# A change to a kernel

A Trainium2 kernel in raw Bass. Each change is traced through the code before it is run; then its result is given, and at the end why.

## The inputs

From the reference program:

~~~python
kernel_name = 'mk_decoder_preln_d2_seqx_r8_8f3ab1'
~~~

The reference program's inputs, by name, type and shape:

~~~text
x: float32 [32, 128, 128]
ctx_1024: float32 [32, 77, 128]
L0_attn_W_attn: float32 [128, 384]
L0_attn_b_attn: float32 [384]
L0_attn_W_proj: float32 [128, 128]
L0_attn_b_proj: float32 [128]
L0_xattn_ln1_w: float32 [128]
L0_xattn_ln1_b: float32 [128]
L0_xattn_ln2_w: float32 [128]
L0_xattn_ln2_b: float32 [128]
L0_xattn_Wq: float32 [128, 1024]
L0_xattn_Wkv: float32 [128, 2048]
L0_xattn_Wo: float32 [1024, 128]
L0_ffn_w_gate: float32 [384, 128]
L0_ffn_w_up: float32 [384, 128]
L0_ffn_w_down: float32 [128, 384]
L1_attn_w_qkv: float32 [384, 128]
L1_attn_w_out: float32 [128, 128]
L1_attn_b_out: float32 [128]
L1_xattn_Wq: float32 [128, 128]
L1_xattn_bq: float32 [128]
L1_xattn_Wkv: float32 [128, 256]
L1_xattn_bkv: float32 [256]
L1_xattn_Wproj: float32 [128, 128]
L1_xattn_bproj: float32 [128]
L1_ffn_gate_w: float32 [64, 128]
L1_ffn_gate_bias: float32 [64]
L1_ffn_eg_w: float32 [64, 64, 128]
L1_ffn_eu_w: float32 [64, 64, 128]
L1_ffn_ed_w: float32 [64, 128, 64]
L1_ffn_sg_w: float32 [128, 128]
L1_ffn_su_w: float32 [128, 128]
L1_ffn_sd_w: float32 [128, 128]
~~~

## The kernel

This version passes the check below. Parts that the changes do not touch are left out, as marked.

~~~python
from contextlib import ExitStack
import concourse.bass as bass
import numpy as np
from concourse import mybir
F32 = mybir.dt.float32
BF16 = mybir.dt.bfloat16
F32R = mybir.dt.float32r
I16 = mybir.dt.int16
I32 = mybir.dt.int32
U16 = mybir.dt.uint16
ALU = mybir.AluOpType
ACT = mybir.ActivationFunctionType
AX = mybir.AxisListType
B, T, C, L = 32, 128, 128, 77
H, D = 16, 8
HC, NC = 4, 4
XH, XD = 16, 64
XC = XH // 2
EPS = 1e-5
MASKED = -1e30
class Names:
    pass
def wait(engine, semaphore, value):
    if isinstance(semaphore, Count):
        semaphore, value = semaphore.semaphore, value + semaphore.before
    if not isinstance(value, int) or value > 0:
        engine.wait_ge(semaphore, value)
def exists(b):
    return not isinstance(b, int) or 0 <= b < B
def tok(t, b):
    if isinstance(b, int):
        return t[:, b * 128:(b + 1) * 128]
    return t[:, bass.ds(b * 128, 128)]
def one(t, b, p=128):
    if isinstance(b, int):
# ... lines 36 to 43 stand in the diff
        self.wq, self.wk, self.wv, self.wo = wq, wk, wv, wo
        self.bq, self.bk, self.bv, self.base = bq, bk, bv, base
        self.k_diag = self.q_pack = self.v_store = None
        self.q_rows = self.k_rows = self.ones = None
        self.s = self.earlier = self.later = None
# ... lines 49 to 67 left out
class Count:
    def __init__(self, semaphore, before):
        self.semaphore, self.before = semaphore, before
class AttentionSemaphores:
# ... lines 72 to 75 left out
    def __init__(self, sem, stage):
# ... lines 77 to 84 left out
        self.keys = count("keys", B)
# ... lines 86 to 96 left out
        self.scores_t = count("scores_t", NC * B)
# ... lines 98 to 107 left out
        self.updated = count("updated", B)
# ... lines 109 to 134 left out
    for src, rows, part in places:
# ... lines 136 to 142 left out
    at = 128 * (b % 2)
# ... lines 144 to 148 left out
def attention_tensor(pe, nc, m, a, tail=None, in_gap=None):
# ... lines 150 to 187 left out
        bank = m.score[c % 2][:, 0:HC * a.columns]
# ... lines 189 to 204 left out
        bank = m.flip[c % 2]
# ... lines 206 to 209 left out
    def weigh(a, b, u, c):
        s, j = a.s, NC * b + c
        wait(pe, s.selected if a.causal else s.exped, j + 1)
        if c == 0:
            wait(pe, s.sums_s, b)
            wait(pe, s.widened, b + 1)
        for h in range(HC):
            last = nc.tensor.matmul(m.mixed[ROWS * h:ROWS * h + ROWS, 128 * c:128 * c + 128],
                                    m.vx[0:a.keys, u % 2, HC * c + h, :], m.pt[0:a.keys, c, h, :],
                                    start=True, stop=True)
        last.then_inc(s.weighted.semaphore, 1)
# ... lines 221 to 233 left out
        before, front = place(a, b - 1), place(a, b - u % 2 + a.ahead)
# ... lines 235 to 282 left out
    def run():
        front(4, 0, 0)
        for b in range(2):
            for c in range(NC):
                scores(a, b, b, c)
            wait(pe, a.s.max_s, b)
            transpose_maxima(a, b, 6)
        front(6, 1, 2)
        scores(a, 2, 2, 0)
        scores_t(a, 0, 0, 0)
        over_sequences(body)
# ... lines 294 to 328 left out
    def copy_inputs(a, q):
        wait(act, a.s.transposed, q + 2)
        wait(act, a.s.valued, q)
        if a.cross:
            nc.scalar.copy(m.ct[:, 0:2 * a.columns].rearrange("p (k t) -> p k t", k=2),
                           m.asked[:, 0:256].rearrange("p (k t) -> p k t", k=2)[:, :, 0:a.columns])
        nc.scalar.copy(m.xt[:], m.front[:, 0:256]).then_inc(a.s.inputs_t.semaphore, 2)
# ... lines 336 to 373 left out
        before, front = place(a, b - 1), place(a, b - u % 2 + a.ahead)
# ... lines 375 to 401 left out
        root_scalar(act, nc, m, m.s, 7, at=EARLY)
# ... lines 403 to 409 left out
        root_scalar(act, nc, m, m.s, 8, at=REST)
# ... lines 411 to 439 left out
def attention_vector(dve, nc, m, a, link, rest_statistics=None, rest_variances=None, rest_norms=None, tail=None, in_gap=None):
# ... lines 441 to 522 left out
    def run(last_statistics):
        values(a, 4)
        normalise(a, 6)
        for c in range(NC):
            maxima(a, 0, c)
        last_statistics()
        dve.wait_ge(m.fs.measured, B)
        variances(nc, m, m.s, link, m.stats, at=REST)
        for c in range(NC):
            maxima(a, 1, c)
        norms(nc, m, m.s, link, 8, m.stats, m.rstd, m.shift, at=REST)
        values(a, 6)
        normalise(a, 8)
        maxima(a, 2, 0)
        over_sequences(body)
# ... lines 538 to 566 left out
def attention_pool(pool, nc, m, a, fill_later=None, tail=None):
# ... lines 568 to 581 left out
    def widen_values(a, b, u):
        wait(pool, a.s.values, b + 1)
        wait(pool, a.s.weighted, NC * (b - 1))
        nc.gpsimd.tensor_copy(m.vx[0:a.keys, u % 2, :, 0:D],
                              tok(a.v_store, b)[0:a.keys].rearrange("p (h d) -> p h d", d=D)).then_inc(a.s.widened.semaphore, 1)
# ... lines 587 to 591 left out
    def body(b, u):
# ... lines 593 to 606 left out
        if a.causal:
# ... lines 608 to 615 stand in the diff
        for q in range(0, a.ahead, 2):
# ... lines 617 to 622 left out
def attention_sync(sp, m, a, load_context=None, load_experts=None, load_more=None, load_slopes=None):
# ... lines 624 to 642 left out
    def load_pair(a, p):
        s = a.s
        wait(sp, s.packed, 96 * p + 96)
        wait(sp, s.scores_t, NC * 2 * (p - RING + 1))
        sp.dma_start(a.q_pack[0:DATA, p % RING, :, :, :].rearrange("r c k t -> r (c k t)").bitcast(F32),
                     a.q_rows[p % 2].rearrange("j r c t -> (j r) (c t)")).then_inc(s.loaded[p % SLOTS].semaphore, 16)
        for j in range(HC):
            sp.dma_start(a.k_diag[FED * j:FED * j + FED, p % RING, j, :, :].bitcast(F32), a.k_rows[p % 2, j])\
# ... lines 651 to 657 stand in the diff
            sp.wait_ge(m.s.zeros, 10)
        if a.paired:
# ... lines 660 to 676 left out
    def save_highs_first(q):
# ... lines 678 to 680 left out
        wait(sp, a.s.keys, q + 2)
# ... lines 682 to 693 left out
    elif a.earlier is None:
# ... lines 695 to 700 left out
# ... lines 701 to 713 stand in the diff
# ... lines 714 to 734 left out
        self.updated = sem(f"{stage}_updated")
# ... lines 736 to 749 left out
def after(p, v, n):
    return (p, v, n) if 0 <= n < STEPS else (p + 1, 1 - v, n - STEPS) if n >= STEPS else (p - 1, 1 - v, n + STEPS)
def wide_tensor(pe, nc, m, s, first):
    def in_parts(out, left_hi, left_lo, right_hi, right_lo, first=True, last=True):
# ... lines 754 to 768 left out
        for part in range(2):
# ... lines 770 to 792 left out
        for part in range(2):
# ... lines 794 to 798 left out
    def weigh(p, v, n):
        j, c, k = STEPS * p + n, n // 2, n % 2
        if n == 0:
            pe.wait_ge(s.contexts, 2 * p + 2)
        if k == 0:
            wait(pe, s.head_lows, XC * p + c - 1)
        pe.wait_ge(s.prob_lows, j + 1)
        for part in range(2):
            keys = slice(256 * part, 256 * part + 256)
            last = in_parts(m.mix[c % 2][:, 256 * k:256 * k + 256], m.kv_hi[:, v, k, part, :], m.kv_lo[:, v, k, part, :],
                            m.pwt_hi[:, k, keys], m.pwt_lo[:, k, keys], part == 0, part == 1)
        last.then_inc(s.weighted, 1)
    def project_out(p, v, c):
# ... lines 812 to 814 left out
        for h in range(2):
            last = in_parts(m.out[:, 0:256].rearrange("p (k t) -> p k t", k=2),
                            m.out_hi[:, 2 * c + h, :], m.out_lo[:, 2 * c + h, :],
                            m.us_hi[:, c % 2, :, h, :], m.us_lo[:, c % 2, :, h, :],
                            first=c == 0 and h == 0, last=c == XC - 1 and h == 1)
# ... lines 820 to 852 left out
    def tail(b, c):
        if (b, c) == (27, 1):
            pe.wait_ge(m.s.products_in, m.product_loads)
            wait(pe, first.keys, B)
        if 27 <= b <= 30 and c % 2 == 1:
            weight_products(2 * (b - 27) + c // 2)
        if (b, c) == (30, 1):
            pe.wait_ge(m.s.zeros, 5)
            wait(pe, first.max_s, B)
            transpose_inputs(0, 0, 0, 0)
        if (b, c) == (30, 3):
            pe.wait_ge(s.inputs_t, 1)
            transpose_inputs(0, 0, 1, 0)
        if (b, c) == (31, 1):
            pe.wait_ge(s.inputs_t, 2)
            ask(0, 0, 0)
        if (b, c) == (31, 3):
            scores(0, 0, 0)
            ask(0, 0, 1)
    def second_scores():
        scores(0, 0, 1)
    def run():
        pe.wait_ge(s.weight_lows, 8)
        pe.wait_ge(m.s.zeros, 6)
        over_pairs(body)
        weigh(PAIRS - 1, 1, STEPS - 1)
        project_out(PAIRS - 1, 1, XC - 1)
        transpose_output(PAIRS - 1, 0)
    return tail, second_scores, run
def wide_scalar(act, nc, m, s):
    def copy_inputs(p, v, k):
        act.wait_ge(s.transposed, 2 * p + k + 1)
        wait(act, s.scores, STEPS * (p - 1))
        nc.scalar.copy(m.kvt_hi[:, v, k, :], m.ask[:, 0:128])
        nc.scalar.copy(m.kvt[:, v, k, :], m.ask[:, 0:256]).then_inc(s.inputs_t, 1)
# ... lines 888 to 932 left out
    def tail(b, c):
        if c == 2 and 27 <= b <= 30:
            weight_highs(2 * (b - 27))
        if c == 0 and 28 <= b <= 31:
            weight_highs(2 * (b - 28) + 1)
        if (b, c) == (30, 2):
            copy_inputs(0, 0, 0)
        if (b, c) == (31, 0):
            copy_inputs(0, 0, 1)
    def first_exponentials(n):
        exponentials(0, 0, n)
    def run():
        over_pairs(body)
        copy_heads(PAIRS - 1, 1, XC - 1)
        copy_output(PAIRS - 1)
# ... lines 948 to 1051 left out
    def tail(b, c):
        step = NC * (b - 18) + c
        if 0 <= step < NORM_STEPS:
            wait(dve, first.measured, B // 2)
            norm_alone(nc, m, link, m.stats, m.rstd, m.shift, 128, FIRST, step)
        elif NORM_STEPS <= step < 2 * NORM_STEPS:
            dve.wait_ge(m.s.stats, B + B // 2)
            norm_alone(nc, m.c, link, m.cstats, m.crstd, m.cshift, L, FIRST, step - NORM_STEPS)
        elif 0 <= step - 2 * NORM_STEPS < RENORM_STEPS:
            renorm_alone(nc, m, link, FIRST, step - 2 * NORM_STEPS)
        if (b, c) == (26, 3):
            wait(dve, first.transposed, B)
            for i in range(4):
                normalise(0, i)
        if c == 2 and 27 <= b <= 30:
            weight_lows(2 * (b - 27))
        if c == 0 and 28 <= b <= 31:
            weight_lows(2 * (b - 28) + 1)
        if (b, c) == (30, 3):
            for i in range(4):
                normalise(1, i)
        if (b, c) == (31, 3):
            copy_queries(0, 0, 0)
# ... lines 1075 to 1077 left out
    def run():
        maxima(0, 0, 1)
        reciprocals(0, 0, 0)
        reciprocals(0, 0, 1)
        over_pairs(body)
        for e in range(2):
            extremes(PAIRS - 2, e)
        head_lows(PAIRS - 1, 1, XC - 1)
        update(PAIRS - 1)
        statistics(PAIRS - 1, 0)
        statistics(PAIRS - 1, 1)
        for e in range(2):
            extremes(PAIRS - 1, e)
        dve.wait_ge(s.measured, 2 * B)
# ... lines 1092 to 1132 left out
    def tail(b):
        if b == 27:
            wait(pool, first.packed, 48 * B)
            nc.gpsimd.memset(m.kv[:, :, :, 1, :], 0.0).then_inc(m.s.zeros, 1)
            pool.wait_ge(m.s.affine_in, 16 * 4)
        if b == 28:
            pool.wait_ge(m.s.zeros, 5)
            inputs(0, 0, 0)
        if b == 29:
            inputs(0, 0, 1)
        if b == 31:
            inputs(0, 0, 4)
    def run():
        wait(pool, first.scores_t, NC * B)
        inputs(0, 0, 2)
        inputs(0, 0, 3)
        wait(pool, first.weighted, NC * B)
        nc.gpsimd.memset(m.pw[:, :, :, KW:256], 0.0).then_inc(m.s.zeros, 1)
        probabilities(0, 0, 0)
        probabilities(0, 0, 1)
        over_pairs(body)
    return tail, run
FI, FT = 384, 3
GB = 4
G = B // GB
# ... lines 1158 to 1179 left out
        self.products = sem(f"{stage}_products")
        self.hidden = sem(f"{stage}_hidden")
        self.hidden_out = sem(f"{stage}_hidden_out")
        self.updated = sem(f"{stage}_updated")
# ... lines 1184 to 1187 left out
    w, at, count = (m.wug, 0, 2 * FT * C // QBLOCK) if n < 8 else (m.wdn, 24, FI // QBLOCK)
# ... lines 1189 to 1195 left out
        last = nc.vector.tensor_reduce(s, blocks, AX.X, ALU.max, apply_absolute_value=True)
    elif n % 8 == 1:
        last = nc.vector.tensor_scalar(s, s, 1.0 / WQMAX, 1e-12, ALU.mult, ALU.max)
    elif n % 8 == 2:
        last = nc.vector.reciprocal(r, s)
    elif n % 8 == 3:
        last = nc.vector.tensor_tensor(blocks, blocks, r.unsqueeze(2).broadcast_to(wide), ALU.mult)
    elif n % 8 == 4:
        last = nc.vector.tensor_scalar(flat, flat, MAGIC, None, ALU.add)
    elif n % 8 == 5:
        last = nc.vector.tensor_scalar(flat, flat, MAGIC, WQMAX, ALU.subtract, ALU.min)
    elif n % 8 == 6:
        last = nc.vector.tensor_scalar(flat, flat, -WQMAX - 1.0, None, ALU.max)
    else:
        last = nc.vector.tensor_tensor(blocks, blocks, s.unsqueeze(2).broadcast_to(wide), ALU.mult)
# ... lines 1211 to 1275 left out
    def hidden(n):
        dve.wait_ge(s.sums, n + 1)
        dve.wait_ge(s.ups, n + 1)
        nc.vector.scalar_tensor_tensor(block(m.gate, n), block(m.gate, n), MAGIC, block(m.up16, n),
                                       ALU.subtract, ALU.mult).then_inc(s.products, 1)
# ... lines 1281 to 1312 left out
def ffn_scalar(act, nc, m, s):
    col = lambda k: m.scal[:, k:k + 1]
    def copy_inputs(g):
        act.wait_ge(s.transposed, g + 1)
        wait(act, s.projected, 2 * FT * (g - 1))
        nc.scalar.activation(m.rqt[:, g % 2, :], m.bank[6][:], ACT.Identity, bias=m.magic[:, 1:2]).then_inc(s.rounded_t, 1)
# ... lines 1319 to 1333 left out
        nc.scalar.activation(block(m.up16, n), block(m.up, n), ACT.Identity, scale=col(FU)).then_inc(s.ups, 1)
# ... lines 1335 to 1367 left out
        last = fill(G + n)
# ... lines 1369 to 1373 left out
def ffn_tensor(pe, nc, m, s, opening):
# ... lines 1375 to 1379 left out
        last = nc.tensor.transpose(m.bank[2][:, t * 128:t * 128 + 128], m.wdn[:, t * 128:t * 128 + 128],
                                   m.ident[:])
# ... lines 1382 to 1402 left out
    def down(n):
        pe.wait_ge(s.hidden, n + 1)
        wait(pe, s.updated, n - 3)
# ... lines 1406 to 1414 left out
def ffn_pool(pool, nc, m, s):
    for n in range(5):
        pool.wait_ge(s.local_max, n + 1)
        nc.gpsimd.partition_all_reduce(m.gmax[:, n:n + 1], m.lmax[:, n:n + 1], 128,
# ... lines 1419 to 1424 stand in the diff
    def __init__(self, sem, stage):
# ... lines 1426 to 1433 stand in the diff
        self.shares = sem(f"{stage}_shares")
        self.gated = sem(f"{stage}_gated")
        self.upped = sem(f"{stage}_upped")
# ... lines 1437 to 1460 stand in the diff
        pe.wait_ge(m.s.route, ROUTE_STEPS * (g + 1))
# ... lines 1462 to 1493 stand in the diff
            last = nc.tensor.transpose(m.misc[:, q * 128:q * 128 + 128], m.yt[:, q * 128:q * 128 + 128],
                                       m.ident[:])
        last.then_inc(s.out_t, 1)
# ... lines 1497 to 1502 stand in the diff
            if k >= LAG:
                project_down(g, k - LAG)
            elif before:
                project_down(g - 1, k - LAG + NT)
            if k == 5 and before:
                transpose_output(g - 1)
            if k == 7 and after:
# ... lines 1510 to 1528 stand in the diff
        else:
# ... lines 1530 to 1536 stand in the diff
        transpose_output(G - 1)
    return tail, gap, run
def group_exists(g):
    return not isinstance(g, int) or 0 <= g < G
def over_groups(engine, body):
    body(0, 0)
    body(1, 1)
    with engine.Fori(1, G // 2 - 1) as i:
        body(2 * i, 0)
        body(2 * i + 1, 1)
# ... lines 1547 to 1556 stand in the diff
    def copy_shares(g):
# ... lines 1558 to 1574 stand in the diff
    def body(g, u):
        before, after = group_exists(g - 1), group_exists(g + 1)
# ... lines 1577 to 1589 stand in the diff
                copy_shares(g + 1)
    def first_exponentials():
        act.wait_ge(s.logits, 1)
# ... lines 1593 to 1599 stand in the diff
            copy_shares(0)
    def gap(n):
        if n == 0:
# ... lines 1603 to 1610 stand in the diff
def moe_vector(dve, nc, m, s, cross, link):
    def normalise(g):
        wait(dve, s.x_t, g)
        for q in range(GB):
            b = GB * g + q
# ... lines 1616 to 1624 stand in the diff
    def route(g, n):
        at = ROUTE_STEPS * g + n
# ... lines 1627 to 1674 left out
        elif n == 13:
            nc.vector.scalar_tensor_tensor(m.sp[:], m.sq[:], float(EK), m.se[:], ALU.is_le, ALU.mult)
            last = nc.vector.tensor_tensor(rows(m.sc, E), rows(m.ms, E), wide(m.ty[:], E), ALU.mult)
        elif n == 14:
            last = nc.vector.tensor_tensor(m.sq[:], m.sp[:], m.sa[:], ALU.add)
# ... lines 1680 to 1703 stand in the diff
            x = tok(m.x, GB * g + q)
            nc.vector.tensor_tensor(x, m.misc[:, q * 128:q * 128 + 128], x, ALU.add)\
                .then_inc(s.updated, 1)
# ... lines 1707 to 1723 stand in the diff
# ... lines 1724 to 1728 left out
    def tail(b, c):
        if 0 <= NC * (b - 23) + c < NORM_STEPS:
            wait(dve, cross.measured, 8)
            norm_alone(nc, m, link, m.stats, m.rstd, m.shift, 128, EARLY, NC * (b - 23) + c)
# ... lines 1733 to 1740 stand in the diff
            for n in range(2 * NC * (b - 29) + 2 * c, 2 * NC * (b - 29) + 2 * c + 2):
# ... lines 1742 to 1776 stand in the diff
        for k in range(2):
            sp.dma_start(m.share_rows[u].rearrange("e (p k t) -> k e p t", k=2, t=T)[k],
                         m.share_t[E * k:E * k + E, :]).then_inc(s.rows_saved, 16)
    def load_share(g, u, k):
        if k == 0:
            sp.wait_ge(s.rows_saved, 32 * g + 32)
        if isinstance(g, int) and g == 0 and k < SHARES:
            wait(sp, cross.scores_t, NC * (B - 4 if k < 2 else B - 2))
        wait(sp, s.hiddens, NT * g + k - SHARES + (k >= SHARES))
        pair = m.share_rows[u, 2 * k:2 * k + 2, :].rearrange("e t -> (e t)").unsqueeze(0).broadcast_to([64, 2 * 512])
        sp.dma_start(m.share_b[:, k % SHARES, :], pair).then_inc(s.share_in[k % SHARES], 16)
    def store(g):
        sp.wait_ge(s.updated, GB * g + GB)
        first = g * GB if isinstance(g, int) else None
        dst = out[first:first + GB] if isinstance(g, int) else out[bass.ds(g * GB, GB)]
        src = x_view[:, first:first + GB, :] if isinstance(g, int) else x_view[:, bass.ds(g * GB, GB), :]
        sp.dma_start(dst.rearrange("b t c -> t b c"), src).then_inc(m.s.stored, 16)
# ... lines 1794 to 1801 left out
class Chain:
    def __init__(self, dve, semaphore):
        self.dve, self.semaphore, self.count = dve, semaphore, 0
# ... lines 1805 to 1808 left out
def inverse_root(nc, m, s, link, n, value, out, p, at=slice(0, B)):
# ... lines 1810 to 1922 left out
def program(nc, io, out):
    arena = ExitStack()
    with arena:
        def sem(name):
            return arena.enter_context(nc.semaphore(name))
        def placer(stack):
            def sb(name, shape, dtype=F32):
                return stack.enter_context(nc.sbuf_tensor(name, shape, dtype))
            return sb
        x_parts = 4
        per = B // x_parts
        m = Names()
        sb = placer(arena)
# ... lines 1936 to 1957 left out
        m.causal = sb("causal", [128, HC * T], BF16)
# ... lines 1959 to 1963 left out
        with ExitStack() as part:
            over = placer(part)
            m.w0 = over("w0", [128, 3 * C])
# ... lines 1967 to 1973 stand in the diff
# ... lines 1974 to 2017 left out
        with ExitStack() as part:
# ... lines 2019 to 2026 stand in the diff
        with ExitStack() as part:
            over = placer(part)
            m.unused_front = over("unused_front", [128, NC * 2 * T])
            m.share_b = over("share_b", [128, SHARES, 512])
# ... lines 2031 to 2047 left out
        with ExitStack() as part:
            over = placer(part)
            m.g16 = over("g16", [128, 3, FT * QW], I16)
# ... lines 2051 to 2059 stand in the diff
        m.o = sb("o", [128, C])
        m.ot = sb("ot", [128, T])
        with ExitStack() as part:
            over = placer(part)
# ... lines 2064 to 2081 left out
            m.wdn_t = over("wdn_t", [128, FI])
# ... lines 2083 to 2102 stand in the diff
        m.k_lo = sb("k_lo", [128, 2 * T])
# ... lines 2104 to 2119 left out
        m.k_diag2 = sb("k_diag2", [128, RING, HC, NC, 2 * (L + L % 2)], F32R)
        m.bank = bank = [arena.enter_context(nc.psum_tensor(f"bank{i}", [128, 512], F32)) for i in range(8)]
# ... lines 2122 to 2129 stand in the diff
        m.s.masks = sem("all_masks")
# ... lines 2131 to 2135 left out
        m.s.wide_in = sem("all_wide_in")
# ... lines 2137 to 2141 left out
        m.s.chain = sem("all_chain")
# ... lines 2143 to 2150 stand in the diff
        m.fs = s2
# ... lines 2152 to 2168 stand in the diff
        attn1.later, cross.earlier = cross, attn1
        stages = (attn0, m.k_diag0, m.q_pack0, m.v_store0), (attn1, m.k_diag1, m.q_pack1, m.v_store1), \
                 (cross, m.k_diag2, m.q_pack2, m.v_store2)
# ... lines 2172 to 2200 left out
        with nc.Block() as block:
            @block.sync
            def _(sp):
# ... lines 2204 to 2209 left out
                def load_more(b):
# ... lines 2211 to 2214 left out
                    if b in (24, 25):
                        for dst, src in product_loads[2 * (b - 24):2 * (b - 24) + 2]:
                            sp.dma_start(dst, src).then_inc(m.s.products_in, 16)
                    if b == 26:
                        for dst, src in affine_loads:
                            sp.dma_start(dst, src).then_inc(m.s.affine_in, 16)
                    if b >= 27:
                        for dst, src in later_loads[4 * (b - 27):4 * (b - 27) + 4]:
                            sp.dma_start(dst, src).then_inc(m.s.wide_in, 16)
                load_x(0)
                sp.dma_start(alibi_rows, io["alibi_rows"]).then_inc(m.s.sloped, 16)
                sp.wait_ge(m.s.weights, m.weights_in)
                for k in range(1, x_parts):
# ... lines 2228 to 2237 stand in the diff
                def load_slopes():
# ... lines 2239 to 2243 left out
                def load_context(q):
                    v = q // 2 % 2
                    wait(sp, s4.transposed, q - 2)
                    sp.dma_start(m.cs[0:L, 2 * v:2 * v + 2, :], io["ctx_1024"][q:q + 2].rearrange("a t c -> t a c"))\
                        .then_inc(s4.copied[v], 16)
# ... lines 2249 to 2255 stand in the diff
            def _(pool):
# ... lines 2257 to 2265 left out
                def clear_values(before):
                    nc.gpsimd.memset(m.vx[:], 0.0).then_inc(m.s.zeros, 1)
                    pool.wait_ge(m.s.zeros, before + 1)
# ... lines 2269 to 2277 left out
                attention_pool(pool, nc, m, attn0, tail=tail)
                run_wide()
                pool.wait_ge(m.s.wide_in, m.wide_loads)
                ffn_pool(pool, nc, m, s2)
# ... lines 2282 to 2292 stand in the diff
                for dst, src in first_loads:
                    nc.scalar.dma_start(dst, src).then_inc(m.s.weights, 16)
                def fill_slot(u):
                    return nc.scalar.copy(m.k_diag0[:, u, :, :, :].rearrange("p h c t -> p (h c) t"),
# ... lines 2297 to 2315 left out
                tail, gap, run_experts = moe_scalar(act, nc, m, s5)
# ... lines 2317 to 2319 left out
            def _(dve):
# ... lines 2321 to 2353 left out
                tail, run_experts = moe_vector(dve, nc, m, s5, s4, link)
# ... lines 2355 to 2357 left out
            def _(pe):
                tail, second_scores, run_wide = wide_tensor(pe, nc, m, s1, s0)
                attention_tensor(pe, nc, m, attn0, tail, lambda n: second_scores() if n == 0 else None)
                run_wide()
                pe.wait_ge(m.s.wide_in, m.wide_loads)
# ... lines 2363 to 2369 stand in the diff
    eye = np.eye(128, dtype=np.float32)
    at = np.arange(T)
# ... lines 2372 to 2374 left out
    hidden = np.where(future, np.float32(MASKED), np.float32(0))
    causal = np.repeat(hidden[:, None, :], HC, 1)
# ... lines 2377 to 2391 left out
def layouts(w):
    place = np.arange(C)
    order = 32 * (place // HC % NC) + D * (place % HC) + place // (NC * HC)
# ... lines 2395 to 2399 left out
    def up(a, shared):
        pairs = a.reshape(E // 2, 2, 64, C).transpose(0, 2, 1, 3).reshape(E // 2, 128, C)
        return np.concatenate([pairs, shared[None]]).transpose(0, 2, 1)
    down = np.concatenate([w["L1_ffn_ed_w"].reshape(E // 2, 2, C, 64).transpose(0, 3, 1, 2).reshape(E // 2, 128, C),
# ... lines 2404 to 2410 stand in the diff
           "cross_wkv": packed(w["L1_xattn_Wkv"], (0,)),
           "wide_w": wide,
           "attn1_wqkv_t": packed(w["L1_attn_w_qkv"].T, (0, 1)), "attn1_wout_t": w["L1_attn_w_out"].T,
           "moe_gate_t": w["L1_ffn_gate_w"].T, "experts": experts}
# ... lines 2415 to 2418 left out
def kernel(**inputs):
# ... lines 2420 to 2427 left out
    io = {n[3:]: nc.dram_tensor(n, a.shape, mybir.dt.from_np(a.dtype), kind="ExternalInput").ap()
# ... lines 2429 to 2432 left out
~~~

## The check

Each version is built for the chip and then run in the instruction-level simulator with its race detector on. The run must end, and the outputs must be finite and agree with the reference within bounds. A version can fail by a data race, a semaphore race, a deadlock, NaN or inf, wrong values, a read of memory that it has not written, or a refusal by the build. The simulator fills memory that was never written with NaN and refuses most reads of bytes that still belong to an earlier tile. The race detector takes semaphore waits and drains, with what follows from them, as order. Queue order serves between TensorE's matmuls and transposes, except in the row-tile case below; on another engine it does not order a compute instruction's write after an earlier compute instruction's read, whatever the distance. It also counts as data races, when nothing orders them, two engines on one PSUM bank and 32-partition quadrant, reads included; two matmuls from different row tiles of one tiling mode into one bank and quadrant; and two Pool instructions in which different Q7 cores both read or both write the same 16 partitions, the cores being counted from each operand's start partition. A wait on an engine's compute instruction covers its earlier compute instructions. Most reads of SBUF or PSUM bytes last written under another tensor's name are refused, padding included.

## Change 1, to the kernel above

~~~diff
--- before.py
+++ after.py
@@ -36,8 +36,8 @@
         return t[0:p, b:b + 1]
     return t[0:p, bass.ds(b, 1)]
 class Attention:
-    def __init__(self, keys, cross, paired, first_value, split_weights, measures_context, causal, mask, wq, wk, wv, wo, bq, bk, bv, base):
-        self.keys, self.cross, self.first_value, self.split_weights = keys, cross, first_value, split_weights
+    def __init__(self, keys, cross, paired, first_value, measures_context, causal, mask, wq, wk, wv, wo, bq, bk, bv, base):
+        self.keys, self.cross, self.first_value = keys, cross, first_value
         self.paired, self.ahead = paired, 8 if paired else 6
         self.measures_context, self.causal, self.mask = measures_context, causal, mask
         self.columns = keys + keys % 2
@@ -608,8 +608,6 @@
             select(b, 3)
         if u % 2 == 1 and place(a, b + 1 + a.ahead):
             add_base(*place(a, b + 1 + a.ahead))
-        if a.split_weights:
-            split_experts(pool, nc, m, m.es, b, u % 2)
         if fill_later is not None:
             fill_later(b)
     if a.earlier is None:
@@ -651,7 +649,7 @@
                 .then_inc(s.loaded[p % SLOTS].semaphore, 16)
     def body(b, u):
         if load_experts is not None:
-            load_experts(b, u % 2)
+            load_experts(b)
         if load_more is not None:
             load_more(b)
         if a.later is not None and b == B - a.ahead - 4:
@@ -701,13 +699,6 @@
         save_queries(a, SLOTS)
         save_keys(a, SLOTS)
     over_sequences(body)
-def split_experts(pool, nc, m, s, k, u):
-    at = slice(k * 128, k * 128 + 128) if isinstance(k, int) else bass.ds(k * 128, 128)
-    pool.wait_ge(s.raw[u], 16 + 8 * (k - u))
-    nc.gpsimd.tensor_copy(m.w_hi[:, :, at], m.raw[:, u, :, :]).then_inc(s.split_hi, 1)
-    pool.wait_ge(s.split_hi, k + 1)
-    nc.gpsimd.tensor_tensor(m.w_lo[:, :, at], m.raw[:, u, :, :], m.w_hi[:, :, at].bitcast(F32),
-                            ALU.subtract).then_inc(s.split, 1)
 class WideSemaphores:
     def __init__(self, sem, stage):
         self.weight_products = sem(f"{stage}_weight_products")
@@ -1419,6 +1410,7 @@
                                        bass.bass_isa.ReduceOp.max).then_inc(s.all_max, 1)
 E, EK, EG, EGK = 64, 6, 8, 4
 NT = E // 2 + 1
+LOADS = 11
 LAG = 3
 SHARES = 4
 class ExpertSemaphores:
@@ -1426,8 +1418,6 @@
         self.normed = sem(f"{stage}_normed")
         self.x_t = sem(f"{stage}_x_t")
         self.x_f = sem(f"{stage}_x_f")
-        self.x_hi = sem(f"{stage}_x_hi")
-        self.x_lo = sem(f"{stage}_x_lo")
         self.logits = sem(f"{stage}_logits")
         self.scores = sem(f"{stage}_scores")
         self.shares_t = sem(f"{stage}_shares_t")
@@ -1437,24 +1427,27 @@
         self.rows_saved = sem(f"{stage}_rows_saved")
         self.share_in = [sem(f"{stage}_share_in{k}") for k in range(SHARES)]
         self.silus = sem(f"{stage}_silus")
-        self.products = sem(f"{stage}_products")
+        self.weighed = sem(f"{stage}_weighed")
+        self.shared_up = sem(f"{stage}_shared_up")
         self.hiddens = sem(f"{stage}_hiddens")
-        self.his = sem(f"{stage}_his")
-        self.los = sem(f"{stage}_los")
         self.downed = sem(f"{stage}_downed")
         self.out_s = sem(f"{stage}_out_s")
         self.out_t = sem(f"{stage}_out_t")
         self.updated = sem(f"{stage}_updated")
-def moe_tensor(pe, nc, m, s):
+VECTOR_STEP = 5
+VECTORS = (NT - 1) // VECTOR_STEP
+def by_vector(k):
+    return k % VECTOR_STEP == VECTOR_STEP - 1 and k < NT - 1
+def moe_tensor(pe, nc, m, s, cross):
     def transpose_inputs(g):
         pe.wait_ge(s.normed, g + 1)
         for q in range(GB):
             last = nc.tensor.transpose(m.misc[:, q * 128:q * 128 + 128], m.xg[:, q, :], m.ident[:])
         last.then_inc(s.x_t, 1)
-    def logits(g):
+    def logits(g, u):
         pe.wait_ge(s.x_f, g + 1)
         for q in range(GB):
-            last = nc.tensor.matmul(m.misc[:, q * E:q * E + E], m.xf[:, q * 128:q * 128 + 128],
+            last = nc.tensor.matmul(m.misc[:, q * E:q * E + E], m.xf[:, u, q * 128:q * 128 + 128],
                                     m.gate_w[:], start=True, stop=True)
         last.then_inc(s.logits, 1)
     def transpose_shares(g):
@@ -1462,32 +1455,25 @@
         for q in range(GB // 2):
             last = nc.tensor.transpose(m.misc[:, q * 128:q * 128 + 128], m.w[:, q * 128:q * 128 + 128], m.ident[:])
         last.then_inc(s.shares_t, 1)
-    def three(bank, w_hi, w_lo, x_hi, x_lo, first=True, last=True):
-        nc.tensor.matmul(bank, w_hi, x_hi, start=first, stop=False)
-        nc.tensor.matmul(bank, w_hi, x_lo, start=False, stop=False)
-        return nc.tensor.matmul(bank, w_lo, x_hi, start=False, stop=last)
     def gate(g, u, k):
-        n, tile = NT * g + k, slice(128 * k, 128 * k + 128)
+        n = NT * g + k
         if k == 0:
-            pe.wait_ge(s.x_hi, g + 1)
-            pe.wait_ge(s.x_lo, g + 1)
-        wait(pe, s.silus, n - 1)
-        x_hi, x_lo = m.x_hi[u][:], m.x_lo[u][:]
-        three(m.gate_bank[(k + u) % 2][:], m.w_hi[:, 0, tile], m.w_lo[:, 0, tile], x_hi, x_lo)\
+            pe.wait_ge(s.x_f, g + 1)
+        wait(pe, s.silus, n - 2)
+        nc.tensor.matmul(m.gate_bank[k % 3][:], m.we[:, 0, 128 * k:128 * k + 128], m.xf[:, u, :], start=True, stop=True)\
             .then_inc(s.gated, 1)
     def up(g, u, k):
-        n, tile = NT * g + k, slice(128 * k, 128 * k + 128)
-        x_hi, x_lo = m.x_hi[u][:], m.x_lo[u][:]
-        wait(pe, s.products, n - 1)
-        three(m.up_bank[(k + u) % 2][:], m.w_hi[:, 1, tile], m.w_lo[:, 1, tile], x_hi, x_lo)\
+        n = NT * g + k
+        wait(pe, s.hiddens, n - 2)
+        nc.tensor.matmul(m.up_bank[k % 3][:], m.we[:, 1, 128 * k:128 * k + 128], m.xf[:, u, :], start=True, stop=True)\
             .then_inc(s.upped, 1)
     def project_down(g, k):
-        n, tile = NT * g + k, slice(128 * k, 128 * k + 128)
+        n = NT * g + k
         if k == 0:
             wait(pe, s.out_s, g)
-        pe.wait_ge(s.los, n + 1)
-        three(m.out_bank[:], m.w_hi[:, 2, tile], m.w_lo[:, 2, tile], m.h_hi[:, k % 3, :], m.h_lo[:, k % 3, :],
-              first=k == 0, last=k == NT - 1).then_inc(s.downed, 1)
+        pe.wait_ge(s.hiddens, n + 1)
+        nc.tensor.matmul(m.out_bank[:], m.we[:, 2, 128 * k:128 * k + 128], m.h[:, k % 3, :],
+                         start=k == 0, stop=k == NT - 1).then_inc(s.downed, 1)
     def transpose_output(g):
         pe.wait_ge(s.out_s, g + 1)
         for q in range(GB):
@@ -1497,6 +1483,8 @@
     def body(g, u):
         before, after = group_exists(g - 1), group_exists(g + 1)
         for k in range(NT):
+            if isinstance(g, int) and g == 0 and k == 2:
+                wait(pe, cross.updated, B)
             if not isinstance(g, int) or g > 0 or k > 1:
                 gate(g, u, k)
                 up(g, u, k)
@@ -1510,19 +1498,19 @@
                 wait(pe, s.updated, GB * g)
                 transpose_inputs(g + 1)
             if k == 9 and after:
-                logits(g + 1)
+                logits(g + 1, 1 - u)
             if k == 28 and after:
                 transpose_shares(g + 1)
     def tail(b, c):
         if (b, c) == (27, 0):
             transpose_inputs(0)
         if (b, c) == (28, 0):
-            logits(0)
+            logits(0, 0)
         if (b, c) == (31, 1):
             transpose_shares(0)
     def gap(n):
         if n == 0:
-            pe.wait_ge(m.es.split, 2)
+            pe.wait_ge(m.s.experts_in, 16 * LOADS)
             gate(0, 0, 0)
         elif n == 1:
             up(0, 0, 0)
@@ -1530,7 +1518,6 @@
             gate(0, 0, 1)
     def run():
         up(0, 0, 1)
-        pe.wait_ge(m.es.split, B + 1)
         over_groups(pe, body)
         for k in range(NT - LAG, NT):
             project_down(G - 1, k)
@@ -1547,10 +1534,9 @@
     body(G - 2, 0)
     body(G - 1, 1)
 def moe_scalar(act, nc, m, s):
-    def copy_inputs(g):
+    def copy_inputs(g, u):
         act.wait_ge(s.x_t, g + 1)
-        wait(act, s.x_lo, g)
-        nc.scalar.copy(m.xf[:], m.misc[:]).then_inc(s.x_f, 1)
+        nc.scalar.copy(m.xf[:, u, :], m.misc[:]).then_inc(s.x_f, 1)
     def routing_scores(g):
         act.wait_ge(s.logits, g + 1)
         nc.scalar.activation(m.sg[:], m.misc[:, 0:GB * E], ACT.Sigmoid).then_inc(s.scores, 1)
@@ -1558,17 +1544,11 @@
         act.wait_ge(s.shares_t, g + 1)
         wait(act, s.rows_saved, 32 * g)
         nc.scalar.copy(m.share_t[:], m.misc[:, 0:256]).then_inc(s.shares, 1)
-    def silu(g, u, k):
+    def silu(g, k):
         n = NT * g + k
         act.wait_ge(s.gated, n + 1)
-        wait(act, s.products, n - 1)
-        nc.scalar.activation(m.sl[:, (k + u) % 2, :], m.gate_bank[(k + u) % 2][:], ACT.Silu)\
-            .then_inc(s.silus, 1)
-    def high_part(g, u, k):
-        n = NT * g + k
-        act.wait_ge(s.hiddens, n + 1)
-        wait(act, s.downed, n - 2)
-        nc.scalar.copy(m.h_hi[:, k % 3, :], m.h[:, (k + u) % 2, :]).then_inc(s.his, 1)
+        wait(act, s.hiddens, n - 2)
+        nc.scalar.activation(m.sl[:, k % 3, :], m.gate_bank[k % 3][:], ACT.Silu).then_inc(s.silus, 1)
     def copy_output(g):
         act.wait_ge(s.downed, NT * (g + 1))
         nc.scalar.copy(m.yt[:], m.out_bank[:]).then_inc(s.out_s, 1)
@@ -1577,13 +1557,9 @@
         for k in range(NT):
             if k == LAG and before:
                 copy_output(g - 1)
-            silu(g, u, k)
-            if k > 1:
-                high_part(g, u, k - 2)
-            elif before:
-                high_part(g - 1, 1 - u, NT - 2 + k)
+            silu(g, k)
             if k == 7 and after:
-                copy_inputs(g + 1)
+                copy_inputs(g + 1, 1 - u)
             if k == 9 and after:
                 routing_scores(g + 1)
             if k == 28 and after:
@@ -1593,7 +1569,7 @@
         nc.scalar.activation(m.sg[:], m.misc[:, 0:GB * E], ACT.Exp, scale=-1.0).then_inc(s.scores, 1)
     def tail(b, c):
         if (b, c) == (27, 1):
-            copy_inputs(0)
+            copy_inputs(0, 0)
         if (b, c) == (28, 1):
             first_exponentials()
         if (b, c) == (31, 2):
@@ -1603,8 +1579,6 @@
             nc.scalar.activation(m.c.root[:, 0:H], m.blocks[:, 0:H], ACT.Silu)
     def run():
         over_groups(act, body)
-        high_part(G - 1, 1, NT - 2)
-        high_part(G - 1, 1, NT - 1)
         copy_output(G - 1)
     return tail, gap, run
 ROUTE_STEPS = 16
@@ -1616,9 +1590,6 @@
             last = nc.vector.tensor_scalar(m.xg[:, q, :], tok(m.x, b), one(m.rstd, b), one(m.shift, b),
                                            ALU.mult, ALU.add)
         last.then_inc(s.normed, 1)
-    def split_inputs(g, u):
-        dve.wait_ge(s.x_f, g + 1)
-        nc.vector.tensor_copy(m.x_hi[u][:], m.xf[:]).then_inc(s.x_hi, 1)
     rows = lambda t, n: t[:].rearrange("p (q n) -> p q n", n=n)
     def wide(t, n):
         return t.unsqueeze(2).broadcast_to([128, GB, n])
@@ -1680,24 +1651,23 @@
         elif n == 15:
             last = nc.vector.tensor_tensor(m.w[:], m.sc[:], m.sq[:], ALU.mult)
         last.then_inc(m.s.route, 1)
-    def product(g, u, k):
+    def hidden(g, k):
         n = NT * g + k
         dve.wait_ge(s.upped, n + 1)
-        dve.wait_ge(s.silus, n + 1)
-        wait(dve, s.hiddens, n - 1)
-        nc.vector.tensor_tensor(m.h1[(k + u) % 2][:], m.up_bank[(k + u) % 2][:],
-                                m.sl[:, (k + u) % 2, :], ALU.mult).then_inc(s.products, 1)
-    def hidden(g, u, k):
-        n = NT * g + k
-        dve.wait_ge(s.products, n + 1)
-        wait(dve, s.los, n - 1)
-        here = (k + u) % 2
-        if k < NT - 1:
+        wait(dve, s.downed, n - 2)
+        h, bank = m.h[:, k % 3, :], m.up_bank[k % 3][:]
+        if by_vector(k):
             dve.wait_ge(s.share_in[k % SHARES], 16 * ((NT - 1) // SHARES * g + k // SHARES + 1))
-            nc.vector.tensor_tensor(m.h[:, here, :], m.share_b[:, k % SHARES, :], m.h1[here][:], ALU.mult)\
-                .then_inc(s.hiddens, 1)
+            nc.vector.tensor_tensor(h, bank, m.share_b[:, k % SHARES, :], ALU.mult).then_inc(s.shared_up, 1)
+            dve.wait_ge(s.shared_up, VECTORS * g + k // VECTOR_STEP + 1)
+            dve.wait_ge(s.silus, n + 1)
+            nc.vector.tensor_tensor(h, h, m.sl[:, k % 3, :], ALU.mult).then_inc(s.hiddens, 1)
         else:
-            nc.vector.tensor_copy(m.h[:, here, :], m.h1[here][:]).then_inc(s.hiddens, 1)
+            if k < NT - 1:
+                dve.wait_ge(s.weighed, (NT - 1 - VECTORS) * g + k - k // VECTOR_STEP + 1)
+            else:
+                dve.wait_ge(s.silus, n + 1)
+            nc.vector.tensor_tensor(h, bank, m.sl[:, k % 3, :], ALU.mult).then_inc(s.hiddens, 1)
     def update(g):
         dve.wait_ge(s.out_t, g + 1)
         for q in range(GB):
@@ -1707,17 +1677,11 @@
     def body(g, u):
         before, after = group_exists(g - 1), group_exists(g + 1)
         for k in range(NT):
-            product(g, u, k)
-            if k > 0:
-                hidden(g, u, k - 1)
-            elif before:
-                hidden(g - 1, 1 - u, NT - 1)
+            hidden(g, k)
             if k == 2 and after:
                 normalise(g + 1)
             if k == 6 and before:
                 update(g - 1)
-            if k == 8 and after:
-                split_inputs(g + 1, 1 - u)
             if 11 <= k < 11 + ROUTE_STEPS and after:
                 route(g + 1, k - 11)
             if k < NORM_STEPS and isinstance(g, int) and g == 0:
@@ -1733,8 +1697,6 @@
         if (b, c) == (26, 2):
             wait(dve, cross.packed, 48 * B)
             normalise(0)
-        if (b, c) == (27, 3):
-            split_inputs(0, 0)
         if (b, c) == (28, 2):
             first_scores()
         if b in (29, 30):
@@ -1742,35 +1704,20 @@
                 route(0, n)
     def run():
         over_groups(dve, body)
-        hidden(G - 1, 1, NT - 1)
         update(G - 1)
     return tail, run
 def moe_pool(pool, nc, m, s):
-    def split_inputs(g, u):
-        pool.wait_ge(s.x_hi, g + 1)
-        wait(pool, s.logits, g + 1)
-        nc.gpsimd.tensor_tensor(m.x_lo[u][:], m.xf[:], m.x_hi[u][:].bitcast(F32), ALU.subtract)\
-            .then_inc(s.x_lo, 1)
-    def low_part(g, u, k):
+    def weigh(g, k):
         n = NT * g + k
-        pool.wait_ge(s.his, n + 1)
-        nc.gpsimd.tensor_tensor(m.h_lo[:, k % 3, :], m.h[:, (k + u) % 2, :],
-                                m.h_hi[:, k % 3, :].bitcast(F32), ALU.subtract).then_inc(s.los, 1)
+        pool.wait_ge(s.silus, n + 1)
+        pool.wait_ge(s.share_in[k % SHARES], 16 * ((NT - 1) // SHARES * g + k // SHARES + 1))
+        nc.gpsimd.tensor_tensor(m.sl[:, k % 3, :], m.sl[:, k % 3, :], m.share_b[:, k % SHARES, :], ALU.mult)\
+            .then_inc(s.weighed, 1)
     def body(g, u):
-        for k in range(NT):
-            if k > 0:
-                low_part(g, u, k - 1)
-            elif group_exists(g - 1):
-                low_part(g - 1, 1 - u, NT - 1)
-            if k == 10 and group_exists(g + 1):
-                split_inputs(g + 1, 1 - u)
-    def tail(b):
-        if b == 29:
-            split_inputs(0, 0)
-    def run():
-        over_groups(pool, body)
-        low_part(G - 1, 1, NT - 1)
-    return tail, run
+        for k in range(NT - 1):
+            if not by_vector(k):
+                weigh(g, k)
+    over_groups(pool, body)
 def moe_sync(sp, m, s, cross, out, x_view):
     def save_shares(g, u):
         sp.wait_ge(s.shares, g + 1)
@@ -1967,7 +1914,7 @@
             m.w0o = over("w0o", [128, C])
             m.w3 = over("w3", [128, 3 * C])
             m.w3o = over("w3o", [128, C])
-        m.x_lo0 = sb("x_lo0", [128, 512], F32R)
+        m.unused_first = sb("unused_first", [128, 512])
         m.sg = sb("sg", [128, GB * E])
         m.sc = sb("sc", [128, GB * E])
         m.w4q = sb("w4q", [128, C])
@@ -2019,8 +1966,8 @@
             over = placer(part)
             m.unused_experts = over("unused_experts", [128, 5 * NT * 128])
             m.v_store2 = over("v_store2", [128, B * C])
-        m.w_hi = sb("w_hi", [128, 3, NT * 128], F32R)
-        m.w_lo = sb("w_lo", [128, 3, NT * 128], F32R)
+        m.we = sb("we", [128, 3, NT * 128])
+        m.unused_rest = sb("unused_rest", [128, 3 * NT * 128])
         with ExitStack() as part:
             over = placer(part)
             m.unused = over("unused", [128, 2])
@@ -2051,9 +1998,6 @@
             m.u16 = over("u16", [128, 2, FT * QW], U16)
         m.score_hi = sb("score_hi", [128, XH, C], F32R)
         m.out_hi = sb("out_hi", [128, XH, C], F32R)
-        with ExitStack() as part:
-            over = placer(part)
-            m.raw = over("raw", [128, 2, 3, 128])
         m.wug = sb("wug", [128, 2 * FT * C])
         m.wdn = sb("wdn", [128, FI])
         m.ys = sb("ys", [128, NC * T])
@@ -2083,20 +2027,15 @@
         with ExitStack() as part:
             over = placer(part)
             m.xg = over("xg", [128, GB, C])
-            m.xf = over("xf", [128, 512])
-            m.x_hi0 = over("x_hi0", [128, 512], F32R)
-            m.x_hi1 = over("x_hi1", [128, 512], F32R)
-            m.x_lo1 = over("x_lo1", [128, 512], F32R)
-            m.sl = over("sl", [128, 2, 512])
-            m.h = over("h", [128, 2, 512])
-            m.h_hi = over("h_hi", [128, 3, 512], F32R)
-            m.h_lo = over("h_lo", [128, 3, 512], F32R)
+            m.xf = over("xf", [128, 2, 512])
+            m.sl = over("sl", [128, 3, 512])
+            m.h = over("h", [128, 3, 512])
+            m.unused_attention = over("unused_attention", [128, 3072])
             m.sa = over("sa", [128, GB * E])
             m.se = over("se", [128, GB * E])
             m.sp = over("sp", [128, GB * E])
             m.sq = over("sq", [128, GB * E])
             m.yt = over("yt", [128, 512])
-        m.x_hi, m.x_lo = (m.x_hi0, m.x_hi1), (m.x_lo0, m.x_lo1)
         m.q_hi = sb("q_hi", [128, 2 * T], F32R)
         m.q_lo = sb("q_lo", [128, 2 * T])
         m.k_hi = sb("k_hi", [128, 2 * T], F32R)
@@ -2122,8 +2061,8 @@
         m.score, m.flip, m.front = bank[0:2], bank[2:4], bank[6]
         m.mix, m.ask, m.out, m.products = bank[4:6], bank[6], bank[7], bank[7]
         m.mixed, m.back, m.asked = bank[4], bank[5], bank[7]
-        m.gate_bank, m.up_bank, m.h1, m.out_bank, m.misc = bank[0:2], bank[2:4], bank[4:6], bank[6], bank[7]
-        m.s, m.es = Names(), Names()
+        m.gate_bank, m.up_bank, m.out_bank, m.misc = (bank[0], bank[1], bank[4]), (bank[2], bank[3], bank[5]), bank[6], bank[7]
+        m.s = Names()
         m.s.loaded = [sem(f"all_loaded{k}") for k in range(x_parts)]
         m.s.patterns = sem("all_patterns")
         m.s.weights = sem("all_weights")
@@ -2143,8 +2082,7 @@
         m.s.zeros = sem("all_zeros")
         m.s.route = sem("all_route")
         m.s.stored = sem("all_stored")
-        m.es.split_hi, m.es.split = sem("experts_split_hi"), sem("experts_split")
-        m.es.raw = [sem("experts_raw0"), sem("experts_raw1")]
+        m.s.experts_in = sem("all_experts_in")
         shared = {n: sem(f"attention_{n}") for n in AttentionSemaphores.NAMES}
         s0, s3, s4 = (AttentionSemaphores(shared, n) for n in range(3))
         s1, s2, s5 = WideSemaphores(sem, "wide"), FeedForwardSemaphores(sem, "ffn"), ExpertSemaphores(sem, "moe")
@@ -2152,17 +2090,17 @@
         s4.copied = [sem("cross_copied0"), sem("cross_copied1")]
         col = lambda k: m.cols[:, k:k + 1]
         attn0 = Attention(
-            keys=T, cross=False, paired=False, first_value=False, split_weights=False, measures_context=True,
+            keys=T, cross=False, paired=False, first_value=False, measures_context=True,
             causal=True, mask=lambda c: m.alibi[:, 512 * c:512 * c + 512],
             wq=m.w0[:, 0:128], wk=m.w0[:, 128:256], wv=m.w0[:, 256:384], wo=m.w0o[:],
             bq=col(0), bk=col(1), bv=col(2), base=m.bases[:, 0, :])
         attn1 = Attention(
-            keys=T, cross=False, paired=True, first_value=True, split_weights=False, measures_context=False,
+            keys=T, cross=False, paired=True, first_value=True, measures_context=False,
             causal=True, mask=lambda c: m.causal[:],
             wq=m.w3[:, 0:128], wk=m.w3[:, 128:256], wv=m.w3[:, 256:384], wo=m.w3o[:],
             bq=col(6), bk=col(6), bv=None, base=m.bases[:, 1, :])
         cross = Attention(
-            keys=L, cross=True, paired=True, first_value=False, split_weights=True, measures_context=False, causal=False, mask=None,
+            keys=L, cross=True, paired=True, first_value=False, measures_context=False, causal=False, mask=None,
             wq=m.w4q[:], wk=m.w4kv[:, 0:128], wv=m.w4kv[:, 128:256], wo=m.w4o[:],
             bq=col(3), bk=col(4), bv=col(5), base=m.bases[:, 2, :])
         attn0.s, attn1.s, cross.s = s0, s3, s4
@@ -2228,10 +2166,13 @@
                     load_x(k)
                 for dst, src in mask_loads:
                     sp.dma_start(dst, src).then_inc(m.s.masks, 16)
-                def load_experts(k, u):
-                    wait(sp, m.es.split, k - 1)
-                    src = io["experts"][k] if isinstance(k, int) else io["experts"][bass.ds(k, 1)].rearrange("a p n c -> p (a n) c")
-                    sp.dma_start(m.raw[:, u, :, :], src).then_inc(m.es.raw[u], 16)
+                def load_experts(b):
+                    k = b - 2
+                    if k == 0:
+                        wait(sp, s3.scores_t, NC * B)
+                    if 0 <= k < LOADS:
+                        at = slice(k * NT * 128 // LOADS, (k + 1) * NT * 128 // LOADS)
+                        sp.dma_start(m.we[:, :, at], io["experts"][:, :, at]).then_inc(m.s.experts_in, 16)
                 sp.wait_ge(m.s.zeros, 4)
                 sp.wait_ge(m.s.filled, 1)
                 sp.wait_ge(m.s.sloped, 16)
@@ -2249,7 +2190,6 @@
                 sp.wait_ge(m.s.zeros, 9)
                 attention_sync(sp, m, attn1, load_context)
                 attention_sync(sp, m, cross, load_context, load_experts)
-                load_experts(B, 0)
                 moe_sync(sp, m, s5, s4, out, x_view)
                 sp.wait_ge(m.s.stored, 16 * G)
             @block.gpsimd
@@ -2282,11 +2222,8 @@
                 clear_values(7)
                 pool.wait_ge(m.s.zeros, 9)
                 attention_pool(pool, nc, m, attn1, fill_later)
-                wait(pool, s3.scores_t, NC * B)
-                tail, run_experts = moe_pool(pool, nc, m, s5)
-                attention_pool(pool, nc, m, cross, tail=tail)
-                split_experts(pool, nc, m, m.es, B, 0)
-                run_experts()
+                attention_pool(pool, nc, m, cross)
+                moe_pool(pool, nc, m, s5)
             @block.scalar
             def _(act):
                 nc.scalar.dma_start(m.blocks[:], io["blocks"]).then_inc(m.s.patterns, 16)
@@ -2363,7 +2300,7 @@
                 opening, run_attention = attention_tensor(pe, nc, m, attn1)
                 ffn_tensor(pe, nc, m, s2, opening)
                 run_attention()
-                tail, gap, run_experts = moe_tensor(pe, nc, m, s5)
+                tail, gap, run_experts = moe_tensor(pe, nc, m, s5, s4)
                 attention_tensor(pe, nc, m, cross, tail, gap)
                 run_experts()
 def constants():
@@ -2404,7 +2341,7 @@
                            w["L1_ffn_sd_w"].T[None]])
     wide = np.concatenate([w["L0_xattn_Wq"].T, w["L0_xattn_Wkv"].T, w["L0_xattn_Wo"]]).reshape(4, XH, XD, C).transpose(2, 1, 0, 3)
     experts = np.stack([up(w["L1_ffn_eg_w"], w["L1_ffn_sg_w"]), up(w["L1_ffn_eu_w"], w["L1_ffn_su_w"]),
-                        down], 2)
+                        down], 2).transpose(1, 2, 0, 3).reshape(128, 3, NT * 128)
     out = {"bias_columns": np.concatenate([columns("L0_attn_b_attn", (0, 1)), columns("L1_xattn_bq", (0,)),
                                            columns("L1_xattn_bkv", (0,))], 1),
            "attn0_wqkv": packed(w["L0_attn_W_attn"], (0, 1)), "cross_wq": packed(w["L1_xattn_Wq"], (0,)),
~~~

### Trace

1. Hunks in order.
- `Attention` loses `split_weights`; `attention_pool` loses `split_experts`; `load_experts(b)` loses its `u`.
- `LOADS = 11`. Semaphores `x_hi`, `x_lo`, `products`, `his`, `los` go; `weighed`, `shared_up` come.
- `moe_tensor`: one matmul replaces three, on banks `k % 3`; `xf[:, u]`; new waits `cross.updated` and `experts_in`.
- `moe_scalar`: `copy_inputs(g, u)`, `silu(g, k)`; `high_part` gone.
- `moe_vector`: `hidden(g, k)` with two branches. `moe_pool`: `weigh` in place on `sl`.
- Layout: `we`, `unused_rest`, `unused_first`, `xf`, `sl`, `h`, `unused_attention`; `raw` gone. Banks 4 and 5 join gate and up.
- Sync loads `we` in 11 pieces; the host array is reshaped.

2. Host array. `up` gives (33, 128, 128); the stack on axis 2 gives (33, 128, 3, 128); `.transpose(1, 2, 0, 3)` gives (128, 3, 33, 128), reshaped to (128, 3, 4224). Tile k is columns 128k to 128k+127, as `m.we[:, 0, 128 * k:128 * k + 128]` reads. Slices are 4224/11 = 384 columns, ending at 4224. The content of each tile equals the old `experts[k]`.

3. Do all 11 loads happen? `if 0 <= k < LOADS` needs b as a Python integer for 2 to 12. The body of `over_sequences` is left out. In the same sync pass `load_context(q)` computes `v = q // 2 % 2` and indexes the Python list `s4.copied[v]`, so its q is an integer; this points to integers for b as well. Then 11 loads give 176, which `pe.wait_ge(m.s.experts_in, 16 * LOADS)` awaits in full. The Trainium skill's DMA page warns that a partial count on a shared semaphore proves nothing; 176 is the full sum, so all bytes have landed before `gate(0, 0, 0)`.

4. Bytes under `we`. It takes the address and size of `w_hi`, 12672 words. `v_store2` starts after 5·4224 = 21120 words, inside `unused_rest` (12672 to 25344), which nothing writes. Can the DMA hit a live attn1 buffer? `wait(sp, s3.scores_t, NC * B)` covers the score operands. Later attn1 readers, if any lie there, would be weighed values: the sync queue has by b = 2 passed cross waits such as `wait(sp, s.scores_t, NC * 2 * (p - RING + 1))`, which follow PE work of cross. Which tensors lie there is in left-out lines; nothing printed conflicts. The wait cannot hang, as attn1's own loads precede it on the queue.

5. Layout of the MoE part, in words. Old: xg 0–512, xf –1024, x_hi0 –1536, x_hi1 –2048, x_lo1 –2560, sl –3584, h –4608, h_hi and h_lo –7680. New: xg –512, xf –1536, sl –3072, h –4608, unused –7680. `sa` to `yt` keep their addresses. `xf[:, 0]`, written at (27, 1), is where `xf` was. `sl[0]` at 1536 is written sooner than `x_hi1` was, but `silu(0, 0)` runs after ACT's attention and after `gated` 1, which is behind PE's last scores. The tensors below this in lines 2104–2119 are not printed.

6. Gate banks, k % 3 (33 is a multiple of 3, so it is also n % 3). Gate n overwrites the bank of n−3; `wait(pe, s.silus, n - 2)` says silu n−3 is done. Up n: `wait(pe, s.hiddens, n - 2)`, hidden n−3 done, which was the last reader. For n = 0, 1, 2 the waits are void: banks 0, 1 and 2, 3 are used as before in the gap; banks 4 and 5 (`mixed`, `back`) are first touched at k = 2, after `wait(pe, cross.updated, B)`. That update needs only PE work already issued, so no cycle arises.

7. `sl`. Silu n waits `hiddens` n−2; hidden n−3 had waited either `weighed` or `silus`, so Pool's in-place access to that slot is behind it too. Pool's `weigh` waits `silus` n+1. Hidden reads after `weighed`. Closed both ways.

8. `weighed` counts. By-vector k are 4, 9, 14, 19, 24, 29: six, so VECTORS = 32 // 5 = 6 and Pool weighs 26 per group. Hidden k = 0 waits 1; k = 5 waits 5 (0, 1, 2, 3, 5); k = 31 waits 31−6+1 = 26; group 1, k = 0 waits 27. `shared_up`: k = 4 waits 1, k = 29 waits 6, group 1 k = 4 waits 7. Exact.

9. The two-step hidden. First `h = bank * share_b`, then a wait on its own `shared_up`, then `h * sl`: the same-engine read after write has its semaphore. PSUM gives one input only. k = 32 uses `silus` and no share, right for the shared expert. Pool's operands are SBUF only.

10. `h` slots: hidden n waits `downed` n−2, so project_down n−3 has read the slot. At a group edge, hidden(1, 0) waits 31, which is project_down(0, 30), issued at PE k = 0 after up(1, 0). No cycle: project_down(0, 30) needs `hiddens` 31 only.

11. `share_b`: load k ≥ 4 waits `hiddens` 33g+k−3, so hidden k−4 is done, and Pool's read precedes that hidden through `weighed`. Load k < 4 waits 33g+k−4, which is hidden 28+k of the group before. `share_in` targets 8g + k//4 + 1 match eight loads per slot per group.

12. `xf` double buffering. At ACT k = 7, `copy_inputs(g + 1, 1 - u)` overwrites what group g−1's gates and ups read. It waits `x_t` g+2, a PE instruction after them, and a wait covers the engine's earlier instructions. `logits(g + 1, 1 - u)` and `gate` wait `x_f`, so RAW holds and `misc` has been read before logits overwrite it.

13. Removed waits. ACT's `downed` wait in `high_part` guarded `h_hi` and, through `his`, `h_lo`, and both are gone. `copy_output(g)` still waits `downed` 33(g+1), which is behind `transpose_output(g-1)`'s read of `yt`. PE `split` waits are replaced by `experts_in`. `project_down(0, 0)` on bank 6 comes at k = 3, after `cross.updated`.

14. Progress of one group: PE k = 3 needs `hiddens` 1 and `out_s` g; ACT does copy_output before silu 3, and it needs project_down(g−1, 32) from PE k = 2. PE k = 7 needs `updated` 4g; DVE does that after hidden 6. The ends: PE drains k = 30 to 32 of the last group, ACT copies, PE transposes, DVE updates. It finishes.

15. Numbers: plain fp32 operands throughout replace a three-term split, so accuracy should not fall.

16. Weighing: no fault follows from printed lines. The riskiest new access is Pool's in-place write of `sl` between ACT and DVE, closed by `dve.wait_ge(s.weighed, ...)` and silu's `hiddens` wait. Residual risk lies in integer b and in unprinted tensors under `we` and `sl`. The forecast is a pass.

Verdict before the run: it passes the check (chance of passing: 73 in 100).

### Result

The version passed the check.

## Why change 1 passed

A near version failed with a data race:

~~~text
RaceCondition: Single-core race (core 0)
WRITE(w4q) without proper synchronization with prior op WRITE(w3) that updates all_wide_in to 80, but this WRITE only waited on all_wide_in >= 0. Both are SDMA packets (numbered per (queue, engine) ring, over the whole run, in the order their producers registered them): prior is packets on HWDGE queue of SP (qSPDynamicHW) engines 0,1,2,3,4,5,6,7,8,9,10,11,12,13,14,15 (#247 on engine 0); current is packets on HWDGE queue of SP (qSPDynamicHW) engines 0,1,2,3,4,5,6,7,8,9,10,11,12,13,14,15 (#250 on engine 0): same ring (engine 0), but no packet from #247 up to (not including) #250 carries DMB or W [cut]
[cut]
~~~

From that version to this one:

~~~diff
--- before.py
+++ after.py
@@ -1915,4 +1915,5 @@
             m.w3 = over("w3", [128, 3 * C])
             m.w3o = over("w3o", [128, C])
+        m.unused_first = sb("unused_first", [128, 512])
         m.sg = sb("sg", [128, GB * E])
         m.sc = sb("sc", [128, GB * E])
@@ -2030,4 +2031,5 @@
             m.sl = over("sl", [128, 3, 512])
             m.h = over("h", [128, 3, 512])
+            m.unused_attention = over("unused_attention", [128, 3072])
             m.sa = over("sa", [128, GB * E])
             m.se = over("se", [128, GB * E])
~~~

The place most easily broken is the layout after the short-lived attention weights. In the order printed, that block holds `w0` (words 0–383), `w0o` (384–511), `w3` (512–895) and `w3o` (896–1023). When the block closes, the next tensors reuse those bytes.

The change deletes `x_lo0`, 512 words, from the head of that reuse, and puts `m.unused_first = sb("unused_first", [128, 512])` there. So `sg` stays at 512–767, `sc` at 768–1023 and `w4q` at 1024–1151, just past `w3o`.

The near version lacks that line. There `sg` and `sc` take 0–511 and `w4q` takes 512–639, inside `w3`. Its message names that pair: the write of `w4q` waited only on `all_wide_in >= 0` after the write of `w3`, both packets on SP's queue. The message thus sets the rule that decides: on SP's queue a second DMA write of the same bytes needs a wait, direct or through other engines, that shows the first complete. The DMA page agrees that one queue does not order two DMAs' writes. With the filler the two loads share no byte, so none is needed.

The remaining handoffs hold by counts: `weighed` is 26 per group, `shared_up` 6, and slots `k % 3` wait for step n−3.

The trace in hindsight. The forecast was right. Steps 6 to 12 decided it, closing the banks, `sl`, `h`, `share_b` and `xf` by counts that recount correctly. The trace missed the layout risk that the near run shows: step 1 lists `unused_first`, but step 5 adds up only the block from `xg` to `yt`, and `w4q` is never placed against `w3`. Step 3 guessed that `b` is an integer, because `over_sequences` is left out; step 4 leaned on unprinted attn1 layout under `we`, and step 5 on unprinted tensors. The pass settles these doubts for the simulator; the chip was not run.

To carry over. When a change deletes a tensor that reuses a closed block's bytes, add up the words of every tensor after it: one whose load shifts onto an earlier DMA's destination must wait for that load and for the last readers of its data, or be kept apart by a filler, as here.
